# A change to a kernel

A Trainium2 kernel in raw Bass. Each change is traced through the code before it is run; then its result is given, and at the end why.

## The inputs

From the reference program:

~~~python
kernel_name = 'mk_gnn_resnorm_d4_gnn_r64_02f18a'
~~~

The reference program's inputs, by name, type and shape:

~~~text
x: float32 [100000, 64]
src: int32 [50000]
dst: int32 [50000]
edge_attr_32: float32 [50000, 32]
edge_attr_64: float32 [50000, 64]
edge_type_10: int32 [50000]
L0_gnn_W1: float32 [64, 128]
L0_gnn_b1: float32 [128]
L0_gnn_W2: float32 [128, 64]
L0_gnn_b2: float32 [64]
L1_gnn_W_out: float32 [64, 64]
L1_gnn_b_out: float32 [64]
L1_gnn_attn_w: float32 [128]
L1_gnn_res_W: float32 [64, 64]
L1_gnn_res_b: float32 [64]
L2_gnn_relation_weight: float32 [10, 64, 64]
L2_gnn_res_fc_w: float32 [64, 64]
L2_gnn_res_fc2_w: float32 [64, 64]
L3_gnn_mW1: float32 [160, 128]
L3_gnn_mb1: float32 [128]
L3_gnn_mW2: float32 [128, 64]
L3_gnn_mb2: float32 [64]
L3_gnn_uW1: float32 [128, 128]
L3_gnn_ub1: float32 [128]
L3_gnn_uW2: float32 [128, 64]
L3_gnn_ub2: float32 [64]
~~~

## The kernel

This version passes the check below. Parts that the changes do not touch are left out, as marked.

~~~python
from contextlib import ExitStack
import concourse.bass as bass
from concourse import mybir
F32 = mybir.dt.float32
BF16 = mybir.dt.bfloat16
I32 = mybir.dt.int32
ALU = mybir.AluOpType
ACT = mybir.ActivationFunctionType
AX_X = mybir.AxisListType.X
P = 128
NODES = 100000
EDGES = 50000
D = 64
# ... lines 14 to 19 stand in the diff
ROWS = 8
NODE_BLOCK = P * ROWS
NODE_TAIL = (NODES - (BLOCKS - 1) * NODE_BLOCK) // ROWS
PADDED = BLOCKS * NODE_BLOCK
TILES = 4
EDGE_BLOCK = TILES * P
SLOTS = BLOCKS * EDGE_BLOCK
COLS = BLOCKS * TILES
FULL = EDGES // EDGE_BLOCK
LEFT = EDGES - FULL * EDGE_BLOCK
# ... lines 30 to 37 left out
class Signal:
    def __init__(self, ctx, nc, name):
        self.sem = ctx.enter_context(nc.semaphore(name))
# ... lines 41 to 43 left out
    def part(self, n, k):
        return self.base + self.step * n + k
    def done(self, n):
        return self.part(n, self.step)
# ... lines 48 to 54 left out
    def done(self, n):
        return self.of.part(n, self.k)
# ... lines 57 to 62 left out
    def done(self, n):
        return self.base[n % self.depth] + self.step * (n // self.depth + 1)
    def end_phase(self):
        self.base = [b + self.step * len(range(k, self.turns, self.depth)) for k, b in enumerate(self.base)]
class Signals:
    def __init__(self, ctx, nc):
        self.ctx, self.nc, self.made, self.used = ctx, nc, {}, []
        self.phase = 0
    def get(self, name, step=1, turns=BLOCKS):
        if name not in self.made:
            self.made[name] = Signal(self.ctx, self.nc, name)
        signal = self.made[name]
        signal.step, signal.turns = step, turns
        self.used.append(signal)
        return signal
    def landing(self, name, transfers=1, depth=4, turns=BLOCKS):
        if name not in self.made:
            self.made[name] = Landing(self.ctx, self.nc, name, depth)
        landing = self.made[name]
        assert landing.depth == depth
        landing.step, landing.turns = 16 * transfers, turns
        self.used.append(landing)
        return landing
# ... lines 86 to 93 left out
    def one(self):
        self.count += 1
        return self.sem, 1
# ... lines 97 to 99 left out
def over_turns(*stages):
    for turn in range(max(lag + blocks for _, lag, blocks in stages)):
        for stage, lag, blocks in stages:
            if 0 <= turn - lag < blocks:
                stage(turn - lag)
# ... lines 105 to 107 left out
def build(nc, ctx, ins, out):
    sig = Signals(ctx, nc)
    def sem(name):
        return ctx.enter_context(nc.semaphore(name))
    def sb(c, name, shape, dt=F32):
        return c.enter_context(nc.sbuf_tensor(f"{name}_{sig.phase}", shape, dt))
    def pb(c, name, shape):
        return c.enter_context(nc.psum_tensor(f"{name}_{sig.phase}", shape, F32))
    def dram(name, shape, dt=F32):
        return nc.dram_tensor(name, shape, dt, kind="Internal").ap()
# ... lines 118 to 125 left out
    own_terms = dram("own_terms", (SLOTS, D))
    flags_b = [dram(f"flags_b{k}", (SLOTS,), BF16) for k in range(2)]
    flags_f = [dram(f"flags_f{k}", (SLOTS,)) for k in range(2)]
    lows_f = [dram(f"lows_f{k}", (SLOTS,)) for k in range(2)]
# ... lines 130 to 135 stand in the diff
    eps = sb(ctx, "eps", [P, 1])
    slot_idx = sb(ctx, "slot_idx", [P, 2, COLS], I32)
    put_out = sb(ctx, "put_out", [P, COLS], I32)
    is_last = sb(ctx, "is_last", [P, COLS])
    is_first = sb(ctx, "is_first", [P, COLS])
    cen2 = sb(ctx, "cen2", [P, W1])
    cen_pair = sb(ctx, "cen_pair", [P, 2, W1])
# ... lines 143 to 146 left out
    w_out_cen = sb(ctx, "w_out_cen", [P, D])
    score_cols = sb(ctx, "score_cols", [P, 2 * CHUNK - 1])
# ... lines 149 to 160 stand in the diff
    m_b1 = sb(ctx, "m_b1", [HID, 1])
    m_w2u = sb(ctx, "m_w2u", [HID, HID])
# ... lines 163 to 184 left out
    def row(v):
        return v.rearrange("(a d) -> a d", a=1)
    def spread(v, n):
        return v.partition_broadcast(n)
    with ExitStack() as c:
        dst_c = sb(c, "dst_c", [BLOCKS, EDGE_BLOCK], I32)
        prev_c = sb(c, "prev_c", [BLOCKS, EDGE_BLOCK], I32)
# ... lines 192 to 197 stand in the diff
        same = [sb(c, f"same{k}", [BLOCKS, EDGE_BLOCK]) for k in range(2)]
# ... lines 199 to 249 left out
        turned = [pb(c, f"turned{k}", [P, TILES, BLOCKS]) for k in range(4)]
# ... lines 251 to 258 stand in the diff
        vector_steps, tensor_steps, scalar_steps = sem("prep_vector"), sem("prep_tensor"), sem("prep_scalar")
        made = {}
        ENDS_TURNED, CARRY_TURNED, COLUMNS_TURNED, V1_TURNED, FC_TURNED, W2T_TURNED, LONG_MADE = range(1, 8)
        main = FULL * EDGE_BLOCK
        with nc.Block() as block:
            @block.gpsimd
            def _(pool):
                nc.gpsimd.memset(dst_c[:, :], NOWHERE).then_inc(cleared, 1)
# ... lines 267 to 272 stand in the diff
                                        base=0, pattern=[[-1, P]], channel_multiplier=1).then_inc(ident_set, 1)
# ... lines 274 to 276 left out
            def _(dve):
                v = Tally(vector_steps)
                vec = nc.vector
                def settle():
                    dve.wait_ge(vector_steps, v.count)
# ... lines 282 to 288 stand in the diff
                vec.memset(u_w1_low[:, :], 0.0).then_inc(tiles_cleared, 1)
                vec.memset(w_out_cen[:, :], 0.0).then_inc(*v.one())
                vec.memset(score_cols[:, :], 0.0).then_inc(*v.one())
                vec.memset(ones_cols[:, :], 0.0).then_inc(*v.one())
                vec.memset(slot_info[:, :, :], 0.0).then_inc(*v.one())
                settle()
                vec.tensor_copy(ones_cols[:, CHUNK - 1:CHUNK], ones[:, 0:1]).then_inc(*v.one())
                dve.wait_ge(numbered, 2)
                dve.wait_ge(rows_in, 16 * ROW_LOADS)
                vec.tensor_copy(edge_c[:, :], edge_i[:, :]).then_inc(*v.one())
                vec.tensor_copy(edge_n[:, :], edge_ni[:, :]).then_inc(*v.one())
                vec.tensor_tensor(same[0][:, :], dst_c[:, :], prev_c[:, :], ALU.is_equal).then_inc(*v.one())
# ... lines 301 to 312 stand in the diff
                vec.scalar_tensor_tensor(out=fenced[:, :], in0=same[1][:, :], scalar=float(SLOTS), in1=edge_c[:, :],
# ... lines 314 to 317 left out
                vec.memset(carried[:, 1, BLOCKS:BLOCKS + 1], float(SLOTS - 1)).then_inc(*v.one())
# ... lines 319 to 325 left out
                vec.tensor_tensor_scan(carried[:, 1, 0:BLOCKS][:, ::-1], ones[0:1, 0:BLOCKS], small_t[:, 1, :][:, ::-1],
                                       float(SLOTS - 1), ALU.mult, ALU.min).then_inc(*v.one())
# ... lines 328 to 414 left out
                for half in range(2):
                    k = slice(half * D, half * D + D)
                    vec.tensor_scalar(cen2[k, 0:D], ident[k, k], -1.0 / D, None, ALU.add).then_inc(*v.one())
                    vec.tensor_tensor(res2[k, :], res2[k, :], ident[k, k], ALU.add).then_inc(*v.one())
# ... lines 419 to 430 left out
                for half in range(2):
                    k = slice(half * D, half * D + D)
                    vec.tensor_scalar(res_pair[k, half, :], res2[k, :], scores[k, 2:3], None, ALU.add).then_inc(*v.one())
# ... lines 434 to 438 left out
                vec.tensor_tensor(product[:, 0, :], cen2[:, 0:D], made_t[0][:, 0:D], ALU.mult).then_inc(*v.one())
# ... lines 440 to 442 left out
                vec.tensor_reduce(cen2[:, D:W1], product[:, 0, :], AX_X, ALU.add).then_inc(*v.one())
# ... lines 444 to 448 left out
                for half in range(2):
                    k = slice(half * D, half * D + D)
                    vec.tensor_copy(cen_pair[k, half, :], cen2[k, :]).then_inc(*v.one())
                dve.wait_ge(tensor_steps, FC_TURNED)
                dve.wait_ge(tensor_steps, W2T_TURNED)
                vec.tensor_copy(fc1_2[:, :], made_t[1][:, 0:D]).then_inc(*v.one())
                vec.tensor_copy(fc2_2[:, :], made_t[1][:, D:P]).then_inc(*v.one())
                vec.tensor_copy(fc1_pair[0:D, 0:D], made_t[1][0:D, 0:D]).then_inc(*v.one())
                vec.tensor_copy(fc1_pair[D:P, D:P], made_t[1][D:P, 0:D]).then_inc(*v.one())
                vec.tensor_copy(long9[:, V_MB2:V_MB2 + HID], made_t[1][0:9, 256:384]).then_inc(*v.one())
                settle()
                for half in range(2):
# ... lines 461 to 467 stand in the diff
                vec.tensor_reduce(slope_mean[:, 0:1], slope[:, :], AX_X, ALU.add).then_inc(*v.one())
# ... lines 469 to 471 left out
                for half in range(2):
                    k = slice(half * D, half * D + D)
                    vec.tensor_scalar(slope_pair[k, half, :], slope[k, :], slope_mean[k, 1:2], None, ALU.add).then_inc(*v.one())
                vec.tensor_copy(m_w2t[:, :], made_t[1][0:D, 128:256]).then_inc(*v.one())
                made["w2t"] = v.count
                for k in range(3):
                    vec.tensor_tensor(half9[:, k:k + 1], ident[0:9, k:k + 1], ident[0:9, k + 3:k + 4], ALU.add).then_inc(*v.one())
                vec.tensor_copy(part9_b[:, 0, :], long9[:, :]).then_inc(*v.one())
                settle()
                vec.tensor_tensor(pick9[:, :], half9[:, :], ident[0:9, 6:9], ALU.add).then_inc(*v.one())
# ... lines 482 to 508 left out
            @block.sync
# ... lines 510 to 517 stand in the diff
                    (prev_c[1:FULL, :], lines(dst[EDGE_BLOCK - 1:main - 1])),
# ... lines 519 to 529 stand in the diff
                    (b1_col[:, :], column(ins["L0_gnn_b1"])), (w2[:, :], ins["L0_gnn_W2"]),
                    (long9[:, V_B1:V_B1 + HID], spread(ins["L0_gnn_b1"], 9)),
                    (vec9[:, 0, :], spread(ins["L0_gnn_b2"], 9)), (vec9[:, 1, :], spread(ins["L1_gnn_res_b"], 9)),
                    (vec9[:, 2, :], spread(ins["L1_gnn_b_out"], 9)), (vec9[:, 3, :], spread(ins["L3_gnn_ub2"], 9)),
                    (w_out2[0:D, :], ins["L1_gnn_W_out"]), (w_out2[D:P, :], ins["L1_gnn_W_out"]),
                    (attn2[:, 0, :], spread(ins["L1_gnn_attn_w"][0:D], P)),
# ... lines 536 to 542 stand in the diff
                    (m_b1[:, :], column(ins["L3_gnn_mb1"])), (m_w2[:, :], ins["L3_gnn_mW2"]),
                    (mb2_col[:, :], column(ins["L3_gnn_mb2"])),
                    (u_w1_2[0:D, :], ins["L3_gnn_uW1"][0:D, :]), (u_w1_2[D:P, :], ins["L3_gnn_uW1"][0:D, :]),
# ... lines 546 to 550 left out
                for to, of in moves:
                    sp.dma_start(to, of).then_inc(weights_in, 16)
                sp.wait_ge(vector_steps, made["flags_made"])
                for k in range(2):
                    sp.dma_start(lines(flags_b[k]), same_b[k][:, :]).then_inc(tables_out, 16)
# ... lines 556 to 567 stand in the diff
                pe.wait_ge(ident_set, 2)
# ... lines 569 to 582 left out
                nc.tensor.matmul(made_t[0][:, 0:D], v1_all[0:D, :], ident[0:D, 0:D], start=True, stop=True).then_inc(tensor_steps, 1)
                pe.wait_ge(weights_in, 16 * WEIGHT_LOADS)
# ... lines 585 to 600 left out
    def of_nodes(table, n, first=SLOTS):
# ... lines 602 to 606 left out
    def of_slots(table, b):
        return table[b * EDGE_BLOCK:(b + 1) * EDGE_BLOCK, :].rearrange("(t p) d -> p t d", p=P)
# ... lines 609 to 612 left out
    class Nodes:
# ... lines 614 to 652 left out
        def load(self, sp, n):
# ... lines 654 to 659 left out
            else:
                table = {"attention": x1_table, "relations": x2_table, "update": x3_table}[self.layer]
# ... lines 662 to 666 left out
        def store(self, sp, n):
# ... lines 668 to 671 left out
            to = {"gcn": x1_table, "attention": x2_table, "relations": x3_table}[self.layer]
# ... lines 673 to 684 left out
        def turn(self, pe, n):
# ... lines 686 to 1006 left out
        def roots(self, act, n, eased=False):
# ... lines 1008 to 1024 left out
        def scale_rows(self, dve, n, masked=True, stored=None):
# ... lines 1026 to 1049 left out
    def flags_of(table, b, parts):
        return table[b * EDGE_BLOCK:(b + 1) * EDGE_BLOCK].partition_broadcast(parts)
# ... lines 1052 to 1386 left out
        def lines(self, table, c):
            first = self.base(c) * EDGE_BLOCK
            return table[first:first + self.chunk * EDGE_BLOCK].rearrange("(r e) -> r e", e=EDGE_BLOCK)
# ... lines 1390 to 1407 left out
        def slide(self, columns, n):
            at = CHUNK - 1 - self.row_of(n)
            return columns[:, at:at + self.chunk]
# ... lines 1411 to 1579 left out
        def after(self, lag, stage, eng):
            def at_chunk_end(n):
                if n % self.chunk == self.chunk - 1:
                    stage(eng, n // self.chunk)
            return at_chunk_end, lag, BLOCKS
    def attention_phase():
        X = CHUNK + 11
        RING, SCANS = X + 4, X + 4
        with ExitStack() as c:
# ... lines 1589 to 1601 left out
            with nc.Block() as block:
# ... lines 1603 to 1641 left out
                def _(pe):
                    def turn(n):
# ... lines 1644 to 1653 left out
                    def match(n):
# ... lines 1655 to 1667 left out
                    def add_up(b):
# ... lines 1669 to 1672 left out
                        to = norm.sum_t[b % 2]
                        nc.tensor.matmul(to[:, :, :], ones3[:, :], out_wide[:, :, :], start=True, stop=False, skip_group_check=True)
                        for t in range(TILES):
                            k = slice(t * P, (t + 1) * P)
                            nc.tensor.matmul(to[:, t, :], scan[:, n % SCANS, k], w_out_cen[:, :], start=False, stop=False,
                                             skip_group_check=True)
                            last = nc.tensor.matmul(to[:, t, :], scan[:, b % SCANS, k], res_pair[:, 1, :], start=False, stop=True,
                                                    skip_group_check=True)
# ... lines 1681 to 1688 left out
                def _(act):
# ... lines 1690 to 1696 left out
                    def keep_chunk(eng, k):
                        soft.keep(eng, k, ACT.Gelu, score_bias[0:CHUNK, 0:1])
                    def squares(n):
                        norm.squares(act, n)
                    def roots(n):
# ... lines 1702 to 1705 left out
                def _(dve):
                    nc.vector.memset(rows[:, :, :, :], 0.0).then_inc(cleared, 1)
                    nc.vector.memset(scan[0:D, :, :], 0.0).then_inc(cleared, 1)
                    dve.wait_ge(cleared, 2)
                    def weigh(b):
# ... lines 1711 to 1718 left out
                    def sum_up(n):
# ... lines 1720 to 1726 left out
                        if n >= SCANS:
                            dve.wait_ge(norm.summed[n - SCANS], norm.summed.done(n - SCANS))
# ... lines 1729 to 1734 left out
                    def powers(n):
                        norm.powers(dve, n)
                    def invert(n):
                        norm.invert(dve, n)
                    def mask(n):
                        norm.mask(dve, n, is_last[:, cols_of(n)])
                    def scale(n):
# ... lines 1742 to 1750 left out
    def relation_phase():
        CH = 7
        X = CH + 8
        RING, SCANS = X + 4, X + 6
        with ExitStack() as c:
            soft = Softmax(c, CH, True, False)
            norm = SlotNorm(c, sums=1)
            got = sb(c, "r_got", [P, RING, TILES, D])
# ... lines 1759 to 1786 stand in the diff
            with nc.Block() as block:
                @block.gpsimd
                def _(pool):
# ... lines 1790 to 1800 left out
                    over_turns((gather, 0, BLOCKS))
# ... lines 1802 to 1808 stand in the diff
                            sp.wait_ge(turned[n - 3], turned.done(n - 3))
                        sp.dma_start(rows[:, n % 3, :, D:P], of_slots(x2_table, b)).then_inc(own_in[n], 16)
                        if n >= 3:
                            sp.wait_ge(scanned[n - 3], scanned.done(n - 3))
# ... lines 1813 to 1836 stand in the diff
                        sp.dma_start(keep[0:D, (m + X) % 3, :], flags_of(betas[1], block_of(m), D)).then_inc(beta_in[m], 16)
                    def load_soft(n):
                        if n % CH == 0:
# ... lines 1840 to 1847 stand in the diff
                    def turn(n):
# ... lines 1849 to 1858 left out
                    def join(n):
                        pe.wait_ge(gathered[n], gathered.done(n))
                        pe.wait_ge(copied[n], copied.done(n))
                        for t in range(TILES):
                            last = nc.tensor.transpose(both_t[0:D, t * P:(t + 1) * P], got[:, n % RING, t, :], ident[:, :])
# ... lines 1864 to 1900 stand in the diff
                    def add_up(m):
                        pe.wait_ge(leaked[m], leaked.done(m))
                        if m >= 1:
                            pe.wait_ge(norm.ready[m - 1], norm.ready.done(m - 1))
# ... lines 1905 to 1917 stand in the diff
                @block.scalar
                def _(act):
                    def copy(n):
                        act.wait_ge(scanned[n], scanned.done(n))
                        if n >= SCANS:
                            act.wait_ge(norm.summed[n - SCANS], norm.summed.done(n - SCANS))
                        k = slice(0 if n >= X else D, P if n < BLOCKS else D)
                        nc.scalar.activation(scan[k, n % SCANS, :], both_t[k, :], ACT.Copy).then_inc(copied[n], 1)
                    def bend(n):
# ... lines 1927 to 1960 stand in the diff
                        dve.wait_ge(gathered[m], gathered.done(m))
                        if n >= 3:
                            dve.wait_ge(turned[n - 3], turned.done(n - 3))
                        row = soft.row_of(m)
# ... lines 1965 to 1967 left out
                    def sum_up(n):
# ... lines 1969 to 1975 left out
                        if min(n, BLOCKS) - 1 >= 0:
                            dve.wait_ge(masks_made[min(n, BLOCKS) - 1], masks_made.done(min(n, BLOCKS) - 1))
                        if n >= 1:
                            dve.wait_ge(copied[n - 1], copied.done(n - 1))
                        k = slice(0 if lower else D, P if upper else D)
                        carry = scan[k, (n - 1) % SCANS, 0:1] if n else 0.0
                        nc.vector.tensor_tensor_scan(both_t[k, ::-1], keep[k, n % 3, ::-1], rows_t[k, ::-1], carry,
# ... lines 1983 to 2010 stand in the diff
                        norm.invert(dve, m)
                    def select(m):
                        norm.mask(dve, m, is_first[:, cols_of(block_of(m))])
                    def scale(m):
                        norm.scale_rows(dve, m)
                    def keep_shares(eng, k):
# ... lines 2017 to 2024 stand in the diff
            sig.end_phase()
    def message_phase():
        with ExitStack() as c:
            norm = SlotNorm(c, masked=False, stored=False)
            rows = sb(c, "m_rows", [P, 4, TILES, P])
            feats = sb(c, "m_feats", [P, 4, TILES, DE])
# ... lines 2031 to 2042 left out
            own_in, feats_in = sig.landing("own_in"), sig.landing("feats_in", 2)
            flags_in, count_in = sig.landing("flags_in", 2, 2, GROUPS), sig.landing("root_in", 1, 2, GROUPS)
            turned, feats_turned, scanned = sig.get("turned"), sig.get("feats_turned"), sig.get("scanned")
            feats_copied, projected, bent, summed = sig.get("feats_copied"), sig.get("projected"), sig.get("bent"), sig.get("added")
            renewed, curved = sig.get("renewed"), sig.get("curved")
            zeros_set = sem("m_zeros_set")
            with nc.Block() as block:
# ... lines 2050 to 2070 left out
                def _(sp):
                    sp.wait_ge(zeros_set, 1)
                    def load(n):
# ... lines 2074 to 2078 left out
                        attr, first = ins["edge_attr_32"], n * EDGE_BLOCK
                        if n == BLOCKS - 1:
                            whole = LEFT // P
# ... lines 2082 to 2097 left out
                def _(pe):
# ... lines 2099 to 2105 left out
                    def turn(n):
# ... lines 2107 to 2129 left out
                    def add_up(n):
# ... lines 2131 to 2133 left out
                        to = norm.sum_t[n % 2]
                        nc.tensor.matmul(to[:, :, :], ones3[:, :], ub2_wide[:, 0:TILES, :], start=True, stop=False, skip_group_check=True)
                        for t in range(TILES):
                            k = slice(t * P, (t + 1) * P)
                            nc.tensor.matmul(to[:, t, :], hidden[:, n % 2, k], u_w2_cen[:, :], start=False, stop=False, skip_group_check=True)
                            last = nc.tensor.matmul(to[:, t, :], both[:, n % 4, k], cen_pair[:, 1, 0:D], start=False, stop=True,
                                                    skip_group_check=True)
# ... lines 2141 to 2220 left out
~~~

## The check

Each version is built for the chip and then run in the instruction-level simulator with its race detector on. The run must end, and the outputs must be finite and agree with the reference within bounds. A version can fail by a data race, a semaphore race, a deadlock, NaN or inf, wrong values, a read of memory that it has not written, or a refusal by the build. The simulator fills memory that was never written with NaN and refuses most reads of bytes that still belong to an earlier tile.

## Change 1, to the kernel above

~~~diff
--- before.py
+++ after.py
@@ -14,6 +14,7 @@
 HID = 128
 DE = 32
 RELS = 10
+PAIRS = RELS // 2
 EPS = 1e-5
 SLOPE = 0.01
 BLOCKS = 98
@@ -130,6 +131,8 @@
     row_low = [dram(f"row_low{k}", (BLOCKS,)) for k in range(2)]
     root9 = dram("root9", (9, SLOTS), BF16)
     count6 = dram("count6", (6, SLOTS), BF16)
+    half_b = dram("half_b", (SLOTS,), BF16)
+    pick_b = [dram(f"pick_b{k}", (SLOTS,), BF16) for k in range(2)]
     betas = [dram(f"betas{k}", (SLOTS,)) for k in range(2)]
     ident = sb(ctx, "ident", [P, P])
     ones = sb(ctx, "ones", [P, P])
@@ -149,12 +152,11 @@
     score_bias = sb(ctx, "score_bias", [P, 1])
     ones_cols = sb(ctx, "ones_cols", [P, 2 * CHUNK - 1])
     res_pair = sb(ctx, "res_pair", [P, 2, D])
-    rel_pair = sb(ctx, "rel_pair", [P, RELS, P])
+    rel_pair = sb(ctx, "rel_pair", [P, PAIRS, P])
     fc1_2 = sb(ctx, "fc1_2", [P, D])
     fc1_pair = sb(ctx, "fc1_pair", [P, P])
     slope_pair = sb(ctx, "slope_pair", [P, 2, D])
     bent_pair = sb(ctx, "bent_pair", [P, 2, D])
-    bent2 = sb(ctx, "bent2", [P, D])
     fc2_2 = sb(ctx, "fc2_2", [P, D])
     m_w1 = sb(ctx, "m_w1", [P, HID])
     m_w1e = sb(ctx, "m_w1e", [DE, HID])
@@ -192,6 +194,9 @@
         next_c = sb(c, "next_c", [BLOCKS, EDGE_BLOCK], I32)
         src_c = sb(c, "src_c", [BLOCKS, EDGE_BLOCK], I32)
         edge_i = sb(c, "edge_i", [BLOCKS, EDGE_BLOCK], I32)
+        type_c = sb(c, "type_c", [BLOCKS, EDGE_BLOCK], I32)
+        type_f = sb(c, "type_f", [BLOCKS, 2, EDGE_BLOCK])
+        type_b = sb(c, "type_b", [BLOCKS, 3, EDGE_BLOCK], BF16)
         edge_ni = sb(c, "edge_ni", [P, COLS], I32)
         rows4 = sb(c, "rows4", [BLOCKS, 4, EDGE_BLOCK])
         edge_c = sb(c, "edge_c", [BLOCKS, EDGE_BLOCK])
@@ -251,8 +256,8 @@
         small_t = pb(c, "small_t", [1, 2, BLOCKS])
         back_t = pb(c, "back_t", [BLOCKS, 2])
         made_t = [pb(c, f"made_t{k}", [P, 512]) for k in range(2)]
-        WEIGHT_LOADS = 34
-        ROW_LOADS = 9
+        WEIGHT_LOADS = 36
+        ROW_LOADS = 11
         cleared, tiles_cleared = sem("cleared"), sem("tiles_cleared")
         rows_in, weights_in, tables_out = sem("rows_in"), sem("weights_in"), sem("tables_out")
         ident_set, numbered = sem("ident_set"), sem("numbered")
@@ -267,6 +272,7 @@
                 nc.gpsimd.memset(prev_c[:, :], NOWHERE).then_inc(cleared, 1)
                 nc.gpsimd.memset(next_c[:, :], NOWHERE).then_inc(cleared, 1)
                 nc.gpsimd.memset(src_c[:, :], 0).then_inc(cleared, 1)
+                nc.gpsimd.memset(type_c[:, :], 0).then_inc(cleared, 1)
                 nc.gpsimd.memset(ident[:, :], 0.0).then_inc(ident_set, 1)
                 pool.wait_ge(ident_set, 1)
                 nc.gpsimd.affine_select(out=ident[:, :], in_=ident[:, :], compare_op=ALU.not_equal, fill=1.0,
@@ -282,7 +288,6 @@
                 vec.memset(ones[:, :], 1.0).then_inc(*v.one())
                 vec.memset(ones3[:, :], 1.0).then_inc(*v.one())
                 vec.memset(eps[:, :], EPS).then_inc(*v.one())
-                vec.memset(rel_pair[:, :, :], 0.0).then_inc(tiles_cleared, 1)
                 vec.memset(cen_pair[:, :, :], 0.0).then_inc(tiles_cleared, 1)
                 vec.memset(fc1_pair[:, :], 0.0).then_inc(tiles_cleared, 1)
                 vec.memset(res_pair[:, :, :], 0.0).then_inc(tiles_cleared, 1)
@@ -301,12 +306,18 @@
                 vec.tensor_tensor(same[1][:, :], dst_c[:, :], next_c[:, :], ALU.is_equal).then_inc(*v.one())
                 vec.tensor_copy(rows4[:, 0, :], src_c[:, :]).then_inc(*v.one())
                 vec.tensor_copy(rows4[:, 1, :], dst_c[:, :]).then_inc(*v.one())
-                settle()
+                vec.tensor_copy(type_f[:, 0, :], type_c[:, :]).then_inc(*v.one())
+                settle()
+                vec.tensor_scalar(type_f[:, 1, :], type_f[:, 0, :], float(PAIRS), None, ALU.is_ge).then_inc(*v.one())
                 for k in range(2):
                     vec.tensor_copy(same_b[k][:, :], same[k][:, :]).then_inc(*v.one())
                     vec.tensor_scalar(lows[k][:, :], same[k][:, :], -1.0, -LOW, ALU.add, ALU.mult).then_inc(*v.one())
                     vec.tensor_scalar(shut[:, k, :], same[k][:, :], -1.0, 1.0, ALU.mult, ALU.add).then_inc(*v.one())
                 settle()
+                vec.scalar_tensor_tensor(out=type_b[:, 0, :], in0=type_f[:, 1, :], scalar=-float(PAIRS), in1=type_f[:, 0, :],
+                                         op0=ALU.mult, op1=ALU.add).then_inc(*v.one())
+                vec.tensor_scalar(type_b[:, 1, :], type_f[:, 1, :], -1.0, 1.0, ALU.mult, ALU.add).then_inc(*v.one())
+                vec.tensor_copy(type_b[:, 2, :], type_f[:, 1, :]).then_inc(*v.one())
                 for k in range(2):
                     vec.tensor_reduce(lowest[:, k:k + 1], lows[k][:, :], AX_X, ALU.min).then_inc(*v.one())
                     vec.tensor_tensor(marked[:, k, :], shut[:, k, :], edge_c[:, :], ALU.mult).then_inc(*v.one())
@@ -461,7 +472,6 @@
                     k = slice(half * D, half * D + D)
                     vec.scalar_tensor_tensor(out=slope[k, :], in0=made_t[1][k, 0:D], scalar=SLOPE, in1=ident[k, k],
                                              op0=ALU.mult, op1=ALU.add).then_inc(*v.one())
-                vec.tensor_scalar(bent2[:, :], cen2[:, 0:D], 1.0 - SLOPE, None, ALU.mult).then_inc(*v.one())
                 vec.tensor_scalar(bent_pair[:, :, :], cen_pair[:, :, 0:D], 1.0 - SLOPE, None, ALU.mult).then_inc(*v.one())
                 vec.memset(slope_pair[:, :, :], 0.0).then_inc(*v.one())
                 settle()
@@ -510,8 +520,8 @@
             def _(sp):
                 def lines(vec):
                     return vec.rearrange("(r e) -> r e", e=EDGE_BLOCK)
-                sp.wait_ge(cleared, 4)
-                dst, src = ins["dst"], ins["src"]
+                sp.wait_ge(cleared, 5)
+                dst, src, types = ins["dst"], ins["src"], ins["edge_type_10"]
                 index_moves = [
                     (dst_c[0:FULL, :], lines(dst[0:main])), (dst_c[FULL:BLOCKS, 0:LEFT], row(dst[main:EDGES])),
                     (prev_c[0:1, 1:EDGE_BLOCK], row(dst[0:EDGE_BLOCK - 1])),
@@ -519,11 +529,12 @@
                     (prev_c[FULL:BLOCKS, 0:LEFT + 1], row(dst[main - 1:EDGES])),
                     (next_c[0:FULL, :], lines(dst[1:main + 1])), (next_c[FULL:BLOCKS, 0:LEFT - 1], row(dst[main + 1:EDGES])),
                     (src_c[0:FULL, :], lines(src[0:main])), (src_c[FULL:BLOCKS, 0:LEFT], row(src[main:EDGES])),
+                    (type_c[0:FULL, :], lines(types[0:main])), (type_c[FULL:BLOCKS, 0:LEFT], row(types[main:EDGES])),
                 ]
                 assert len(index_moves) == ROW_LOADS
                 for to, of in index_moves:
                     sp.dma_start(to, of).then_inc(rows_in, 16)
-                sp.wait_ge(tiles_cleared, 5)
+                sp.wait_ge(tiles_cleared, 4)
                 rel = ins["L2_gnn_relation_weight"].rearrange("r i o -> i r o")
                 moves = [
                     (w1_2[0:D, :], ins["L0_gnn_W1"]), (w1_2[D:P, :], ins["L0_gnn_W1"]),
@@ -536,7 +547,8 @@
                     (attn2[:, 1, :], spread(ins["L1_gnn_attn_w"][D:P], P)),
                     (b_out_all[:, :], spread(ins["L1_gnn_b_out"], P)),
                     (res2[0:D, :], ins["L1_gnn_res_W"]), (res2[D:P, :], ins["L1_gnn_res_W"]),
-                    (rel_pair[0:D, :, 0:D], rel), (rel_pair[D:P, :, D:P], rel),
+                    (rel_pair[0:D, :, 0:D], rel[:, 0:PAIRS, :]), (rel_pair[0:D, :, D:P], rel[:, PAIRS:RELS, :]),
+                    (rel_pair[D:P, :, 0:D], rel[:, 0:PAIRS, :]), (rel_pair[D:P, :, D:P], rel[:, PAIRS:RELS, :]),
                     (fc_raw[:, 0, 0, :], ins["L2_gnn_res_fc_w"]), (fc_raw[:, 0, 1, :], ins["L2_gnn_res_fc_w"]),
                     (fc_raw[:, 1, 0, :], ins["L2_gnn_res_fc2_w"]), (fc_raw[:, 1, 1, :], ins["L2_gnn_res_fc2_w"]),
                     (m_w1[:, :], ins["L3_gnn_mW1"][0:P, :]), (m_w1e[:, :], ins["L3_gnn_mW1"][P:P + DE, :]),
@@ -556,12 +568,14 @@
                     sp.dma_start(lines(flags_f[k]), same[k][:, :]).then_inc(tables_out, 16)
                     sp.dma_start(lines(lows_f[k]), lows[k][:, :]).then_inc(tables_out, 16)
                     sp.dma_start(column(row_low[k]), lowest[:, k:k + 1]).then_inc(tables_out, 16)
+                for k, table in enumerate((half_b, pick_b[0], pick_b[1])):
+                    sp.dma_start(lines(table), type_b[:, k, :]).then_inc(tables_out, 16)
                 sp.wait_ge(vector_steps, made["thirds_made"])
                 for k in range(9):
                     sp.dma_start(lines(root9[k, :]), thirds_b[:, k // 3, :]).then_inc(tables_out, 16)
                 for k in range(6):
                     sp.dma_start(lines(count6[k, :]), thirds_b[:, 3 + k // 3, :]).then_inc(tables_out, 16)
-                sp.wait_ge(tables_out, 16 * (8 + 15))
+                sp.wait_ge(tables_out, 16 * (8 + 3 + 15))
                 sp.wait_ge(weights_in, 16 * WEIGHT_LOADS)
             @block.tensor
             def _(pe):
@@ -1759,28 +1773,31 @@
             rows = sb(c, "r_rows", [P, 3, TILES, P])
             keep = sb(c, "r_keep", [P, 3, EDGE_BLOCK])
             scan = sb(c, "r_scan", [P, SCANS, EDGE_BLOCK])
-            masked = sb(c, "r_masked", [P, RELS, EDGE_BLOCK])
-            kind = sb(c, "r_kind", [P, 3, EDGE_BLOCK], I32)
-            feats = sb(c, "r_feats", [P, 3, TILES, P])
-            bent = sb(c, "r_bent", [D, 2, EDGE_BLOCK])
-            pair = sb(c, "r_pair", [D, 2, EDGE_BLOCK])
+            masked = sb(c, "r_masked", [P, 2, PAIRS, EDGE_BLOCK])
+            half = sb(c, "r_half", [P, 3, EDGE_BLOCK], BF16)
+            pick = sb(c, "r_pick", [P, 4, EDGE_BLOCK], BF16)
+            feats = sb(c, "r_feats", [P, 3, TILES, 2, D])
+            picked = sb(c, "r_picked", [P, 2, EDGE_BLOCK])
+            bent = sb(c, "r_bent", [P, 2, EDGE_BLOCK])
+            pair = sb(c, "r_pair", [P, 2, EDGE_BLOCK])
             moved = sb(c, "r_moved", [P, EDGE_BLOCK])
             mixed = sb(c, "r_mixed", [P, 2, EDGE_BLOCK])
-            rising = sb(c, "r_rising", [P, EDGE_BLOCK])
+            plain = sb(c, "r_plain", [P, EDGE_BLOCK])
             leaky = sb(c, "r_leaky", [P, 2, EDGE_BLOCK])
             rows_t = pb(c, "r_rows_t", [P, EDGE_BLOCK])
             both_t = pb(c, "r_both_t", [P, EDGE_BLOCK])
-            proj_t = [pb(c, f"r_proj_t{h}", [P, EDGE_BLOCK]) for h in range(2)]
+            source_t = pb(c, "r_source_t", [P, EDGE_BLOCK])
+            own_t = pb(c, "r_own_t", [P, EDGE_BLOCK])
             out_t = pb(c, "r_out_t", [P, EDGE_BLOCK])
             gathered = sig.landing("gathered", TILES)
             own_in, same_in, beta_in = sig.landing("own_in"), sig.landing("same_in"), sig.landing("beta_in")
-            feats_in = sig.landing("feats_in", 3)
+            feats_in, half_in, pick_in = sig.landing("feats_in", 4), sig.landing("half_in", 1), sig.landing("pick_in", 2)
             weighed = sig.get("weighed")
             turned, scanned, copied = sig.get("turned", 1, BLOCKS + X), sig.get("scanned", 1, BLOCKS + X), sig.get("copied", 1, BLOCKS + X)
-            joined, masks_made, projected = sig.get("joined"), sig.get("masks_made", RELS), sig.get("projected", RELS)
-            bent_made, paired, scored = sig.get("bent"), sig.get("paired"), sig.get("scored")
-            moved_made, mixed_made, written = sig.get("moved"), sig.get("mixed"), sig.get("written")
-            raised, leaked = sig.get("rising"), sig.get("leaked")
+            joined, masks_made, projected = sig.get("joined"), sig.get("masks_made", PAIRS), sig.get("projected")
+            picked_made, bent_made, paired, scored = sig.get("picked"), sig.get("bent"), sig.get("paired"), sig.get("scored")
+            sum_kept, moved_made, mixed_made, written = sig.get("sum_kept"), sig.get("moved"), sig.get("mixed"), sig.get("written")
+            plain_made, leaked = sig.get("rising"), sig.get("leaked")
             cleared = sem("r_cleared")
             def block_of(n):
                 return BLOCKS - 1 - n
@@ -1802,7 +1819,7 @@
                 @block.sync
                 def _(sp):
                     soft.load_first(sp)
-                    sp.wait_ge(cleared, 4)
+                    sp.wait_ge(cleared, 2)
                     def load(n):
                         b = block_of(n)
                         if n >= 3:
@@ -1813,24 +1830,27 @@
                         sp.dma_start(keep[D:P, n % 3, :], flags_of(flags_f[1], b, D)).then_inc(same_in[n], 16)
                     def load_feats(n):
                         b = block_of(n)
+                        attr, first = ins["edge_attr_64"], b * EDGE_BLOCK
                         if n >= 3:
                             sp.wait_ge(masks_made[n - 3], masks_made.done(n - 3))
+                        sp.dma_start(half[:, n % 3, :], flags_of(half_b, b, P)).then_inc(half_in[n], 16)
                         if n >= 3:
                             sp.wait_ge(projected[n - 3], projected.done(n - 3))
-                        attr, types = ins["edge_attr_64"], ins["edge_type_10"]
-                        first = b * EDGE_BLOCK
-                        if b == BLOCKS - 1:
-                            whole = LEFT // P
-                            sp.dma_start(feats[:, n % 3, 0:whole, D:P],
-                                         attr[first:first + whole * P, :].rearrange("(t p) d -> p t d", p=P)).then_inc(feats_in[n], 16)
-                            sp.dma_start(feats[0:LEFT - whole * P, n % 3, whole, D:P],
-                                         attr[first + whole * P:EDGES, :]).then_inc(feats_in[n], 16)
-                            sp.dma_start(kind[:, n % 3, 0:LEFT], types[first:EDGES].partition_broadcast(P)).then_inc(feats_in[n], 16)
-                        else:
-                            for h in range(2):
-                                sp.dma_start(feats[:, n % 3, 2 * h:2 * h + 2, D:P],
-                                             of_slots(attr, b)[:, 2 * h:2 * h + 2, :]).then_inc(feats_in[n], 16)
-                            sp.dma_start(kind[:, n % 3, :], types[first:first + EDGE_BLOCK].partition_broadcast(P)).then_inc(feats_in[n], 16)
+                        for k in range(2):
+                            if b == BLOCKS - 1:
+                                whole = LEFT // P
+                                sp.dma_start(feats[:, n % 3, 0:whole, k, :],
+                                             attr[first:first + whole * P, :].rearrange("(t p) d -> p t d", p=P)).then_inc(feats_in[n], 16)
+                                sp.dma_start(feats[0:LEFT - whole * P, n % 3, whole, k, :],
+                                             attr[first + whole * P:EDGES, :]).then_inc(feats_in[n], 16)
+                            else:
+                                for h in range(2):
+                                    sp.dma_start(feats[:, n % 3, 2 * h:2 * h + 2, k, :],
+                                                 of_slots(attr, b)[:, 2 * h:2 * h + 2, :]).then_inc(feats_in[n], 16)
+                        if n >= 4:
+                            sp.wait_ge(picked_made[n - 4], picked_made.done(n - 4))
+                        for k in range(2):
+                            sp.dma_start(pick[k * D:k * D + D, n % 4, :], flags_of(pick_b[k], b, D)).then_inc(pick_in[n], 16)
                     def load_betas(m):
                         sp.wait_ge(soft.beta_out[m // CH], soft.beta_out.done(m // CH))
                         sp.wait_ge(scanned[m + X - 3], scanned.done(m + X - 3))
@@ -1840,8 +1860,8 @@
                             soft.load(sp, n // CH)
                     def store(n):
                         norm.store(sp, n, of_slots(x3_table, block_of(n)))
-                    over_turns((load, 0, BLOCKS), (load_feats, 0, BLOCKS), (load_soft, 1, BLOCKS), soft.after(9, soft.store_betas, sp),
-                               (load_betas, X, BLOCKS), (store, X + 5, BLOCKS))
+                    over_turns((load, 0, BLOCKS), (load_betas, X, BLOCKS), (load_feats, 0, BLOCKS), (load_soft, 1, BLOCKS),
+                               soft.after(9, soft.store_betas, sp), (store, X + 5, BLOCKS))
                     norm.wait_stored(sp)
                 @block.tensor
                 def _(pe):
@@ -1864,37 +1884,36 @@
                         last.then_inc(joined[n], 1)
                     def project(n):
                         pe.wait_ge(feats_in[n], feats_in.done(n))
-                        if n >= 2:
-                            pe.wait_ge(paired[n - 2], paired.done(n - 2))
+                        if n >= 1:
+                            pe.wait_ge(bent_made[n - 1], bent_made.done(n - 1))
                         for t in range(TILES):
-                            nc.tensor.matmul(proj_t[n % 2][:, t * P:(t + 1) * P], feats[:, n % 3, t, :], ident[:, :],
+                            nc.tensor.matmul(own_t[:, t * P:(t + 1) * P], feats[:, n % 3, t].rearrange("p k d -> p (k d)"), ident[:, :],
                                              start=(t == 0), stop=False, skip_group_check=True)
-                        for r in range(RELS):
-                            pe.wait_ge(masks_made[n], masks_made.part(n, r + 1))
-                            nc.tensor.matmul(proj_t[n % 2][:, :], rel_pair[:, r, :], masked[:, r, :], start=False,
-                                             stop=(r == RELS - 1), skip_group_check=True).then_inc(projected[n], 1)
+                        if n >= 1:
+                            pe.wait_ge(picked_made[n - 1], picked_made.done(n - 1))
+                        for k in range(PAIRS):
+                            pe.wait_ge(masks_made[n], masks_made.part(n, k + 1))
+                            nc.tensor.matmul(source_t[:, :], rel_pair[0:D, k, :], masked[0:D, n % 2, k, :], start=(k == 0),
+                                             stop=(k == PAIRS - 1), skip_group_check=True)
+                            last = nc.tensor.matmul(own_t[:, :], rel_pair[D:P, k, :], masked[D:P, n % 2, k, :], start=False,
+                                                    stop=(k == PAIRS - 1), skip_group_check=True)
+                        last.then_inc(projected[n], 1)
                     def match(n):
                         pe.wait_ge(paired[n], paired.done(n))
                         if n % CH == 0:
                             if n // CH - 1 >= 0:
                                 pe.wait_ge(soft.kept[n // CH - 1], soft.kept.done(n // CH - 1))
-                        last = nc.tensor.matmul(soft.score_t[:, :], soft.slide(ones_cols[0:D], n), pair[:, n % 2, :],
+                        last = nc.tensor.matmul(soft.score_t[:, :], soft.slide(ones_cols, n), pair[:, n % 2, :],
                                                 start=(n % CH == 0), stop=(n % CH == CH - 1), skip_group_check=True)
                         last.then_inc(scored[n], 1)
                         if n % CH == CH - 1:
                             pe.wait_ge(scored[n], scored.done(n))
                             pe.sem_inc(soft.scored[n // CH], 1)
                     def write(m):
-                        n = m + X
-                        pe.wait_ge(copied[n], copied.done(n))
+                        pe.wait_ge(sum_kept[m], sum_kept.done(m))
                         if m >= 1:
-                            pe.wait_ge(raised[m - 1], raised.done(m - 1))
-                        if m >= 1:
-                            pe.wait_ge(leaked[m - 1], leaked.done(m - 1))
-                        nc.tensor.matmul(out_t[0:D, :], fc1_pair[:, 0:D], scan[:, n % SCANS, :], start=True, stop=False,
-                                         skip_group_check=True)
-                        nc.tensor.matmul(out_t[0:D, :], fc1_pair[:, D:P], scan[:, m % SCANS, :], start=False, stop=True,
-                                         skip_group_check=True)
+                            pe.wait_ge(plain_made[m - 1], plain_made.done(m - 1))
+                        nc.tensor.matmul(out_t[0:D, :], fc1_2[:, :], scan[:, m % SCANS, :], start=True, stop=True, skip_group_check=True)
                         pe.wait_ge(mixed_made[m], mixed_made.done(m))
                         nc.tensor.matmul(out_t[D:P, :], fc2_2[D:P, :], mixed[D:P, m % 2, :], start=True, stop=True,
                                          skip_group_check=True).then_inc(written[m], 1)
@@ -1905,13 +1924,13 @@
                         to = norm.sum_t[0]
                         for t in range(TILES):
                             k = slice(t * P, (t + 1) * P)
-                            nc.tensor.matmul(to[:, t, :], leaky[:, m % 2, k], bent2[:, :], start=(t == 0), stop=False, skip_group_check=True)
-                            last = nc.tensor.matmul(to[:, t, :], scan[:, m % SCANS, k], cen_pair[:, 1, 0:D], start=False, stop=True,
+                            nc.tensor.matmul(to[:, t, :], leaky[:, m % 2, k], cen2[:, 0:D], start=(t == 0), stop=False, skip_group_check=True)
+                            last = nc.tensor.matmul(to[:, t, :], scan[D:P, m % SCANS, k], cen2[D:P, 0:D], start=False, stop=True,
                                                     skip_group_check=True)
                         last.then_inc(norm.summed[m], 1)
                     def turn_shares(eng, k):
                         soft.turn_shares(eng, k, soft.total_entered, k)
-                    over_turns((add_up, X + 4, BLOCKS), (turn, 1, BLOCKS + X), (write, X + 3, BLOCKS), (match, 4, BLOCKS),
+                    over_turns((turn, 1, BLOCKS + X), (add_up, X + 4, BLOCKS), (write, X + 3, BLOCKS), (match, 4, BLOCKS),
                                soft.after(6, soft.turn_peaks, pe), soft.after(8, soft.turn_totals, pe),
                                (join, 1, BLOCKS), (project, 2, BLOCKS),
                                soft.after(5, soft.turn_ends, pe), soft.after(7, soft.turn_sums, pe), soft.after(8, turn_shares, pe))
@@ -1927,34 +1946,35 @@
                         act.wait_ge(projected[n], projected.done(n))
                         if n >= 2:
                             act.wait_ge(paired[n - 2], paired.done(n - 2))
-                        nc.scalar.activation(bent[:, n % 2, :], proj_t[n % 2][D:P, :], ACT.Tanh).then_inc(bent_made[n], 1)
+                        nc.scalar.activation(bent[:, n % 2, :], own_t[:, :], ACT.Tanh).then_inc(bent_made[n], 1)
+                    def keep_sum(m):
+                        if m + X >= 0:
+                            act.wait_ge(copied[m + X], copied.done(m + X))
+                        nc.scalar.activation(scan[0:D, m % SCANS, :], scan[0:D, (m + X) % SCANS, :], ACT.Copy).then_inc(sum_kept[m], 1)
                     def move(m):
-                        n = m + X
-                        act.wait_ge(copied[n], copied.done(n))
+                        if m + X >= 0:
+                            act.wait_ge(copied[m + X], copied.done(m + X))
                         if m >= 1:
                             act.wait_ge(mixed_made[m - 1], mixed_made.done(m - 1))
-                        nc.scalar.activation(moved[D:P, :], scan[0:D, n % SCANS, :], ACT.Copy).then_inc(moved_made[m], 1)
-                    def rise(m):
+                        nc.scalar.activation(moved[D:P, :], scan[0:D, (m + X) % SCANS, :], ACT.Copy).then_inc(moved_made[m], 1)
+                    def take(m):
                         act.wait_ge(written[m], written.done(m))
                         if m >= 1:
                             act.wait_ge(leaked[m - 1], leaked.done(m - 1))
-                        nc.scalar.activation(rising[:, :], out_t[:, :], ACT.Relu).then_inc(raised[m], 1)
+                        nc.scalar.activation(plain[:, :], out_t[:, :], ACT.Copy).then_inc(plain_made[m], 1)
                     def squares(m):
                         norm.squares(act, m)
                     def roots(m):
                         norm.roots(act, m)
                     def keep_chunk(eng, k):
                         soft.keep(eng, k, ACT.Copy, None)
-                    over_turns((squares, X + 4, BLOCKS), (copy, 1, BLOCKS + X), (roots, X + 4, BLOCKS), (bend, 3, BLOCKS),
-                               (move, X + 2, BLOCKS), (rise, X + 3, BLOCKS),
-                               soft.after(5, keep_chunk, act), soft.after(7, soft.weigh, act))
+                    over_turns((copy, 1, BLOCKS + X), (bend, 3, BLOCKS), (move, X + 1, BLOCKS), (keep_sum, X + 1, BLOCKS), (squares, X + 4, BLOCKS),
+                               (roots, X + 4, BLOCKS), (take, X + 3, BLOCKS), soft.after(5, keep_chunk, act), soft.after(7, soft.weigh, act))
                 @block.vector
                 def _(dve):
                     nc.vector.memset(rows[:, :, :, :], 0.0).then_inc(cleared, 1)
-                    nc.vector.memset(feats[:, :, :, :], 0.0).then_inc(cleared, 1)
-                    nc.vector.memset(kind[:, :, :], 0).then_inc(cleared, 1)
-                    nc.vector.memset(scan[0:D, :, :], 0.0).then_inc(cleared, 1)
-                    dve.wait_ge(cleared, 4)
+                    nc.vector.memset(feats[:, :, :, :, :], 0.0).then_inc(cleared, 1)
+                    dve.wait_ge(cleared, 2)
                     def weigh(m):
                         n = m + X
                         dve.wait_ge(soft.shares_kept[m // CH], soft.shares_kept.done(m // CH))
@@ -1983,28 +2003,35 @@
                                                      ALU.mult, ALU.add).then_inc(scanned[n], 1)
                     def mask(n):
                         dve.wait_ge(joined[n], joined.done(n))
-                        dve.wait_ge(feats_in[n], feats_in.done(n))
-                        for r in range(RELS):
-                            if n:
-                                dve.wait_ge(projected[n - 1], projected.part(n - 1, r + 1))
-                            nc.vector.scalar_tensor_tensor(out=masked[:, r, :], in0=kind[:, n % 3, :], scalar=float(r),
+                        dve.wait_ge(half_in[n], half_in.done(n))
+                        if n >= 2:
+                            dve.wait_ge(projected[n - 2], projected.done(n - 2))
+                        for k in range(PAIRS):
+                            nc.vector.scalar_tensor_tensor(out=masked[:, n % 2, k, :], in0=half[:, n % 3, :], scalar=float(k),
                                                            in1=both_t[:, :], op0=ALU.is_equal, op1=ALU.mult).then_inc(masks_made[n], 1)
+                    def pick_out(n):
+                        dve.wait_ge(projected[n], projected.done(n))
+                        dve.wait_ge(pick_in[n], pick_in.done(n))
+                        if n >= 2:
+                            dve.wait_ge(paired[n - 2], paired.done(n - 2))
+                        nc.vector.tensor_tensor(picked[:, n % 2, :], source_t[:, :], pick[:, n % 4, :], ALU.mult).then_inc(picked_made[n], 1)
                     def pair_up(n):
                         dve.wait_ge(bent_made[n], bent_made.done(n))
+                        dve.wait_ge(picked_made[n], picked_made.done(n))
                         if n >= 2:
                             dve.wait_ge(scored[n - 2], scored.done(n - 2))
-                        nc.vector.tensor_tensor(pair[:, n % 2, :], proj_t[n % 2][0:D, :], bent[:, n % 2, :], ALU.mult).then_inc(paired[n], 1)
+                        nc.vector.tensor_tensor(pair[:, n % 2, :], picked[:, n % 2, :], bent[:, n % 2, :], ALU.mult).then_inc(paired[n], 1)
                     def mix(m):
                         dve.wait_ge(moved_made[m], moved_made.done(m))
                         if m >= 2:
                             dve.wait_ge(written[m - 2], written.done(m - 2))
                         nc.vector.tensor_tensor(mixed[D:P, m % 2, :], moved[D:P, :], scan[D:P, m % SCANS, :], ALU.mult).then_inc(mixed_made[m], 1)
                     def leak(m):
-                        dve.wait_ge(raised[m], raised.done(m))
+                        dve.wait_ge(plain_made[m], plain_made.done(m))
                         if m >= 2:
                             dve.wait_ge(norm.summed[m - 2], norm.summed.done(m - 2))
-                        nc.vector.scalar_tensor_tensor(out=leaky[:, m % 2, :], in0=out_t[:, :], scalar=SLOPE / (1.0 - SLOPE),
-                                                       in1=rising[:, :], op0=ALU.mult, op1=ALU.add).then_inc(leaked[m], 1)
+                        nc.vector.scalar_tensor_tensor(out=leaky[:, m % 2, :], in0=plain[:, :], scalar=SLOPE, in1=plain[:, :],
+                                                       op0=ALU.mult, op1=ALU.max).then_inc(leaked[m], 1)
                     def powers(m):
                         norm.powers(dve, m)
                     def invert(m):
@@ -2017,8 +2044,9 @@
                         soft.keep_shares(eng, k, weighed, (k - 1) * CH - 1)
                     over_turns(soft.after(6, soft.run_peaks, dve), soft.after(8, soft.copy_fades, dve), soft.after(8, soft.run_totals, dve),
                                soft.after(9, keep_shares, dve),
-                               (weigh, X, BLOCKS), (sum_up, 1, BLOCKS + X), (powers, X + 4, BLOCKS), (mix, X + 2, BLOCKS), (leak, X + 3, BLOCKS),
-                               (mask, 1, BLOCKS), (invert, X + 4, BLOCKS), (select, X + 4, BLOCKS), (scale, X + 4, BLOCKS), (pair_up, 3, BLOCKS),
+                               (sum_up, 1, BLOCKS + X), (pick_out, 3, BLOCKS), (pair_up, 3, BLOCKS), (mix, X + 2, BLOCKS),
+                               (powers, X + 4, BLOCKS), (leak, X + 3, BLOCKS),
+                               (mask, 1, BLOCKS), (invert, X + 4, BLOCKS), (select, X + 4, BLOCKS), (scale, X + 4, BLOCKS), (weigh, X, BLOCKS),
                                soft.after(5, soft.raise_rows, dve), soft.after(6, soft.enter_peaks, dve), soft.after(6, soft.raise_all, dve),
                                soft.after(6, soft.soften, dve), soft.after(7, soft.sum_rows, dve),
                                soft.after(8, soft.enter_totals, dve), soft.after(8, soft.sum_all, dve), soft.after(8, soft.share_out, dve))
~~~

### Trace

1. Hunks in diff order.
- `PAIRS = 5`.
- DRAM tables `half_b` and `pick_b`.
- `rel_pair` becomes [P,5,P]; `bent2` is gone.
- Prep tiles `type_c`, `type_f` and `type_b` are added.
- WEIGHT_LOADS goes 34 to 36, ROW_LOADS 9 to 11, `cleared` 4 to 5, `tiles_cleared` 5 to 4.
- Vector prep computes half and pick flags; sync stores them, so `tables_out` gains 3.
- Relation phase: `masked` is [P,2,5,512]; `half`, `pick`, `picked` and `plain` are new; `source_t` and `own_t` replace `proj_t`; `half_in`, `pick_in`, `picked` and `sum_kept` signals are new.
- `load_feats` is rewritten, and the sync stage list is reordered.
- Tensor `project`, `match`, `write` and `add_up` change.
- Scalar gains `keep_sum` and `take`.
- Vector loses two memsets (`kind`, `scan[0:D]`), gains `pick_out`, and is reordered.

2. Prep counts. The pool memsets dst, prev, next, src and type, which gives 5. `index_moves` has dst 2, prev 3, next 2, src 2, type 2, which gives 11. The rel moves go from two to four, so 34 + 2 = 36. `tiles_cleared` keeps cen_pair, fc1_pair, res_pair and u_w1_low, which is 4. The four rel moves fill all four 64 x 64 corners of each of the 5 entries, so the removed memset of `rel_pair` leaves no unwritten byte. `tables_out` is 4·2 + 3 + 15, matching `16 * (8 + 3 + 15)`.

3. Are the `type_b` stores ordered after their writes? `type_f[:, 0, :]` is written after the `rows_in` wait, then `settle()`, then `type_f[:, 1, :]`, then the second `settle()`, then `type_b`. The stores follow `sp.wait_ge(vector_steps, made["flags_made"])`. That same wait already covers `lowest`, which is written later than `type_b` on the same counter. The stores are covered.

4. Arithmetic of the pairing. Type 7 gives is_ge = 1, half = 7 - 5 = 2, pick[0:D] = 0, pick[D:P] = 1. `rel_pair[0:D, 2, D:P]` holds relation 7, so source_t rows 64..127 are right and `picked` zeroes rows 0..63. Both halves of own_t carry the edge features because `feats` holds them twice. `ones_cols` has its ones column on all 128 partitions, so `match` sums the correct half. The values agree with the old scheme.

5. PSUM and operands. The old five banks were rows_t, both_t, two proj_t and out_t; the new five are rows_t, both_t, source_t, own_t and out_t. `mask` and `pick_out` each read only one tensor from PSUM, which the Trainium skill's PSUM page allows. In `project`, own_t is written after `bent_made[n-1]` and source_t after `picked_made[n-1]`, which are their readers. `start=(k == 0)` opens source_t, and the first feature matmul opens own_t. SBUF growth in the relation phase is -6144 + 3072 + 4096 + 4096 - 2816 = 2304 bytes a partition, which is small.

6. Landing counts. `feats_in` has four transfers: on block 97 two per k, elsewhere two per k, so 4 each turn. LEFT is 336, whole is 2, and 80 rows remain; the other rows of slot 0 hold the memset zero. `half` slot n%3 is reloaded after `masks_made[n-3]`, and `pick` slot n%4 after `picked_made[n-4]`. These match.

7. Output path. `keep_sum(m)` copies scan[0:D] from slot (m+15)%21 to slot m%21, after `copied[m+15]`. The later reuse by copy m+21 waits for `norm.summed[m]`. `write` waits `sum_kept[m]`; fc1 is linear, so applying `fc1_2` to both halves equals the two old matmuls. `leak` now reads only `plain`, and `write` waits `plain_made[m-1]` before overwriting out_t. max(0.01x, x) is the leaky function, so cen2 replaces bent2 correctly. No fault in this part.

8. Does anything still read the scan lower half that the deleted memset `scan[0:D, :, :]` zeroed? In `sum_up`, `carry = scan[k, (n - 1) % SCANS, 0:1]`. The printed `copy` writes the lower half only for n >= X = 15. The first lower scan is therefore n = 15 with carry from slot 14, partitions 0..63. Copy 14 writes only D:P, and `keep_sum(14)` runs at turn 30. Nothing printed has written those bytes when sum_up(15) runs at turn 16. The definition of `lower` is left out, but `load_betas` for m = 0 fills `keep[0:D, 15 % 3]`, which fits n = 15. This would be a read of unwritten memory, if reached.

9. Sync order. The old list placed `soft.after(9, soft.store_betas, sp)` before `(load_betas, X, BLOCKS)`. The new list is load, load_betas, load_feats, load_soft, store_betas, store. When does each first run? `after` fires when n % 7 == 6 with lag 9. For n = 6 that is turn 15, and store_betas gets k = 0. `load_betas` has lag X = 15, so m = 0 falls on turn 15 as well. Within turn 15 the sync queue now meets load_betas(0) first.

10. load_betas(0) begins with `sp.wait_ge(soft.beta_out[0 // CH], soft.beta_out.done(0))`. The body of `store_betas` is left out, but its engine argument is `sp` and it is the stage named for writing the betas tables that load_betas reads. No other printed line raises `beta_out`. The transfer that meets the wait is then behind the wait on the same instruction stream. A sequencer runs its own stream in order, so sync stops for ever at turn 15. The same collision would recur at turns 22, 29 and onward: 7k + 15 in both lists.

11. Does something else release it? The prior turn 14 has n = 5, not a chunk end, so no earlier store_betas exists. Vector, scalar and tensor raise nothing in printed lines that sync could use. Feeding `beta_in[0]` depends on the DMA behind this wait, so the scan for n = 15 lacks its keep flags. Its beta wait is in lines left out; if present, the unwritten carry of step 8 is not read before the stall.

12. Other reorderings. On vector, `weigh(m)` at turn m + 15 precedes sum_up(m + 15) at turn m + 16, and keep_shares(k) at turn 7k + 15 still comes ahead of weigh(7k). On scalar, copy precedes move and keep_sum, which read `copied[m + X]` of the same turn. Neither closes a cycle.

13. Weighing. Two faults stand. The swapped sync stages block turn 15 on every schedule, given that store_betas raises beta_out. The missing zero in scan slot 14 comes one turn later and depends on the betas that never arrive. The forecast is a deadlock in the relation phase, with sync stuck on `beta_out`; the unwritten read is the second candidate.

Verdict before the run: it deadlocks (chance of passing: 3 in 100).

### Result

The version deadlocked.

~~~text
DeadlockException: Deadlock detected!
simulate(): machine quiescent with 14 timeline(s) still parked — deadlock:
  Core 0: SP waits for an instruction of its own.
  Core 0: SP is stuck at I-44546 (EventSemaphore, just before kernel.py:1857): f_beta_out_0 (Sem198) is 64 and must be >= 80. SP I-44563 (DMACopy, kernel.py:1579) would add 16, but comes 12 instructions after this wait, on the same engine; 6 more instructions would add to it.
  Core 0: ACT is stuck at I-51824 (Activation, kernel.py:1944): scanned (Sem176) is 334 and must be >= 335. DVE I-54236 (TensorScalarPtr, kernel.py:2002) would add 1, but comes 2 instructions after I-54234, where DVE is stuck; 195 more instructions would add to it.
  Core 0: DVE is stuck at I-54234 (EventSemaphore, just before kernel.py:2002): beta_in_0 (Sem208) is 400 and must be >= 416. SP I-44547 (DMACopy, kernel.py:1857) would add 16, but comes 1 instruction after I-44546, where SP is stuck; 24 more instructions would add to it.
  Core 0: PL is stuck at I-43234 (EventSemaphore, just 
~~~

## Trying a fix

Steps 9 and 10 found it: SP stands at line 1857 with `f_beta_out_0` 64 below 80, its increment 12 instructions later on SP. DVE's `beta_in_0`, 400 below 416, follows. The repair restores the stage order, and the zeroed scan carry of step 8.

~~~diff
--- before.py
+++ after.py
@@ -1820,5 +1820,5 @@
                 def _(sp):
                     soft.load_first(sp)
-                    sp.wait_ge(cleared, 2)
+                    sp.wait_ge(cleared, 3)
                     def load(n):
                         b = block_of(n)
@@ -1861,6 +1861,6 @@
                     def store(n):
                         norm.store(sp, n, of_slots(x3_table, block_of(n)))
-                    over_turns((load, 0, BLOCKS), (load_betas, X, BLOCKS), (load_feats, 0, BLOCKS), (load_soft, 1, BLOCKS),
-                               soft.after(9, soft.store_betas, sp), (store, X + 5, BLOCKS))
+                    over_turns((load, 0, BLOCKS), (load_feats, 0, BLOCKS), (load_soft, 1, BLOCKS),
+                               soft.after(9, soft.store_betas, sp), (load_betas, X, BLOCKS), (store, X + 5, BLOCKS))
                     norm.wait_stored(sp)
                 @block.tensor
@@ -1975,5 +1975,6 @@
                     nc.vector.memset(rows[:, :, :, :], 0.0).then_inc(cleared, 1)
                     nc.vector.memset(feats[:, :, :, :, :], 0.0).then_inc(cleared, 1)
-                    dve.wait_ge(cleared, 2)
+                    nc.vector.memset(scan[0:D, :, :], 0.0).then_inc(cleared, 1)
+                    dve.wait_ge(cleared, 3)
                     def weigh(m):
                         n = m + X
~~~

`store_betas` now precedes `load_betas` whenever both fall in one turn, so the wait has its transfer in front of it. The restored memset writes slot 14, partitions 0 to 63, before `sum_up(15)` reads it as carry; `cleared` reaches 3 and both waits ask for 3. No tile is added. The remaining risk is a fault past turn 15, in softmax or norm lines left out, that the stall hid; the printed waits show none. Chance of passing: 85 in 100.

The patched version passed the check.

The run confirms that restoring the sync order cures the deadlock; the patched version was not run on a chip. The memset hunk was not tested alone, so the need for it is not proven. It zeroes all slots of `scan[0:D, :, :]`, though the first lower carry reads one column of slot 14. Sync's wait for 3 orders more than the printed sync code needs. The sync list and the `scan` memset return to the first kernel's; the pairing of relations stays.

## Why change 1 failed

An engine cannot pass its own wait, so an increment that only its own later instructions supply cannot release it. This follows from the code, in which `over_turns` issues the stages of one turn in list order. The Trainium skill's DMA page agrees that a semaphore wait is met on the issuing sequencer before dispatch.

Before the change, `soft.after(9, soft.store_betas, sp)` stood ahead of `(load_betas, X, BLOCKS)`. A chip would hang too, since no other engine issues that transfer.

The trace in hindsight. Steps 9 and 10 decided it, and they hold. Step 10 leaned on the left-out body of `store_betas`; the message confirms it by placing the missing transfer on SP. Step 11's conditional beta wait is settled by the message too, since DVE stands at it. Step 3 rested on an unseen `flags_made` value, and step 12's claim of no cycle covered left-out waits; the patched version keeps both and passed. The unwritten carry of step 8 was never reached in the failing run, and no run tested it alone; the patched version zeroes `scan[0:D, :, :]` again.

To carry over. When the stages of a software-pipelined list are reordered, compute the turns on which each stage fires. Where a wait needs an increment that only the same engine supplies, the instruction that supplies it must be issued before that wait, in an earlier turn or, within one turn, earlier in the list or earlier in the same stage.
